# A change to a kernel

A Trainium2 kernel in raw Bass for eight cores. Each change is traced through the code before it is run; then its result is given, and at the end why.

## The inputs

From the reference program:

~~~python
kernel_name = 'mk_macaron_d1_jaxref_1024_bb3f45'
def setup_inputs(seed: int = 0):
    np.random.seed(seed)
    _w = jnp.asarray
    def _L0_attn_setup():
        import jax, jax.numpy as jnp
        import numpy as np
        B, S, E, H = (4, 4096, 1024, 16)
        D = E // H
        def _xavier(key, out_f, in_f):
            lim = float(np.sqrt(6.0 / (in_f + out_f)))
            return jax.random.uniform(key, (out_f, in_f), jnp.float32, -lim, lim)
        def _feature_map(t):
            return jax.nn.elu(t) + 1.0
        key = jax.random.key(seed)
        ks = jax.random.split(key, 9)
        x = jax.random.normal(ks[0], (B, S, E), jnp.float32)
        Wq = _xavier(ks[1], E, E)
        Wk = _xavier(ks[2], E, E)
        Wv = _xavier(ks[3], E, E)
        Wo = _xavier(ks[4], E, E)
        bq = jnp.zeros((E,), jnp.float32)
        bk = jnp.zeros((E,), jnp.float32)
        bv = jnp.zeros((E,), jnp.float32)
        bo = jnp.zeros((E,), jnp.float32)
        return {'x': x, 'Wq': Wq, 'bq': bq, 'Wk': Wk, 'bk': bk, 'Wv': Wv, 'bv': bv, 'Wo': Wo, 'bo': bo}
    _L0_attn_in = _L0_attn_setup()
    def _L0_ffn_setup():
        import jax, jax.numpy as jnp
        import numpy as np
        DIM = 1024
        MOE_HID = 512
        SHARED_HID = 2048
        N_EXPERTS = 16
        TOP_K = 2
        NORM_TOPK_PROB = True
        key = jax.random.key(seed)
        ks = jax.random.split(key, 9)
        s = 0.02
        x = jax.random.normal(ks[0], (2, 1024, DIM), dtype=jnp.float32)
        Wg = jax.random.normal(ks[1], (N_EXPERTS, DIM), dtype=jnp.float32) * s
        We_gate = jax.random.normal(ks[2], (N_EXPERTS, MOE_HID, DIM), dtype=jnp.float32) * s
        We_up = jax.random.normal(ks[3], (N_EXPERTS, MOE_HID, DIM), dtype=jnp.float32) * s
        We_down = jax.random.normal(ks[4], (N_EXPERTS, DIM, MOE_HID), dtype=jnp.float32) * s
        Ws_gate = jax.random.normal(ks[5], (SHARED_HID, DIM), dtype=jnp.float32) * s
        Ws_up = jax.random.normal(ks[6], (SHARED_HID, DIM), dtype=jnp.float32) * s
        Ws_down = jax.random.normal(ks[7], (DIM, SHARED_HID), dtype=jnp.float32) * s
        Wsg = jax.random.normal(ks[8], (1, DIM), dtype=jnp.float32) * s
        return {'x': x, 'Wg': Wg, 'We_gate': We_gate, 'We_up': We_up, 'We_down': We_down, 'Ws_gate': Ws_gate, 'Ws_up': Ws_up, 'Ws_down': Ws_down, 'Wsg': Wsg}
    _L0_ffn_in = _L0_ffn_setup()
    _d = {
        "L0_attn_x": _L0_attn_in["x"],
        "L0_attn_Wq": _L0_attn_in["Wq"],
        "L0_attn_bq": _L0_attn_in["bq"],
        "L0_attn_Wk": _L0_attn_in["Wk"],
        "L0_attn_bk": _L0_attn_in["bk"],
        "L0_attn_Wv": _L0_attn_in["Wv"],
        "L0_attn_bv": _L0_attn_in["bv"],
        "L0_attn_Wo": _L0_attn_in["Wo"],
        "L0_attn_bo": _L0_attn_in["bo"],
        "L0_ffn_Wg": _L0_ffn_in["Wg"],
        "L0_ffn_We_gate": _L0_ffn_in["We_gate"],
        "L0_ffn_We_up": _L0_ffn_in["We_up"],
        "L0_ffn_We_down": _L0_ffn_in["We_down"],
        "L0_ffn_Ws_gate": _L0_ffn_in["Ws_gate"],
        "L0_ffn_Ws_up": _L0_ffn_in["Ws_up"],
        "L0_ffn_Ws_down": _L0_ffn_in["Ws_down"],
        "L0_ffn_Wsg": _L0_ffn_in["Wsg"],
    }
    _x0 = _d["L0_attn_x"]
    _d["L0_attn_x"] = jax.random.normal(jax.random.fold_in(jax.random.key(seed), 1), (8, 2048, 1024), dtype=_x0.dtype)
    del _x0
    return _d
~~~

## The kernel

This version passes the check below. Parts that the changes do not touch are left out, as marked.

~~~python
import numpy as np
from contextlib import ExitStack
import concourse.bass as bass
import concourse.mybir as mybir
from concourse.bass_utils import run_bass_kernel_spmd
F32 = mybir.dt.float32
BF16 = mybir.dt.bfloat16
I32 = mybir.dt.int32
AF = mybir.ActivationFunctionType
ALU = mybir.AluOpType
AX = mybir.AxisListType
D = 1024
T = 2048
NTT = T // 128
# ... lines 15 to 24 left out
FFN1, FFN2 = 0, 1
NYP = (4, 8)
LN_F1, LN_AT, LN_F2 = 0, 1, 2
# ... lines 28 to 31 left out
class Plan:
    def __init__(self, lead, tail):
        self.units = []
        for m in lead.replace(" ", ""):
            if m == "S":
                i = sum(u[0] == "S" for u in self.units)
                self.units.append(("S", i // 4, i % 4))
            else:
                self.units.append(("R", sum(u[0] == "R" for u in self.units), 0))
        self.units += [("S", g, b) for g, b in tail]
        self.S = {(u[1], u[2]): n for n, u in enumerate(self.units) if u[0] == "S"}
        self.R = {u[1]: n for n, u in enumerate(self.units) if u[0] == "R"}
        self.first = {self.S[7, b]: self.S[6, b] for b in range(4)} if len(tail) == 8 else {}
        self.G0, self.D0, self.A0, self.hslot, self.cons = [], [], [], [], []
        g = d = a = i = 0
        for n, u in enumerate(self.units):
# ... lines 48 to 51 left out
            g += 2 if u[0] == "S" else 1
            i += u[0] == "S"
# ... lines 54 to 56 left out
            elif n not in self.first.values():
                self.cons += [("add", a + o + 1) for o in range(8)]
                d += 8
                a += 8
        if len(tail) == 8:
            for n, u in enumerate(self.units):
                if u[0] == "S" and u[1] >= 6:
                    self.hslot[n] = {(6, 0): 0, (6, 1): 1, (7, 0): 2, (7, 1): 3,
                                     (6, 2): 0, (7, 2): 2, (6, 3): 1, (7, 3): 3}[u[1], u[2]]
        self.n_g, self.n_d = g, d
        self.rows = {}
        for k in range(NR):
            self.rows.setdefault(self.R[max(k - 1, 0)] - 1, []).append(k)
P = [Plan("SSSS SSSS SS RRSRRSRRR SRSRRSRRSRRR SRSRRSRRSRRR SRRSRRRSRRRSRRRR SRRSRRRSRRRSRRRR",
          [(7, 0), (7, 1), (7, 2), (7, 3)]),
     Plan("SSSS SSSS SS RRS RRRS RRRS RRRS RRRS RRRS RRRS RRRS RRRS RRRS RRRS RRRS RRRRS RRRRS RRRR",
          [(6, 0), (6, 1), (7, 0), (7, 1), (6, 2), (7, 2), (6, 3), (7, 3)])]
NU = len(P[0].units)
N_G = P[0].n_g
# ... lines 76 to 85 stand in the diff
           **{(P[1].S[0, 1], j): [("ln", 12 + j)] for j in range(4)},
           (P[1].S[0, 2], 0): [("lg", 3)]},
}
for _b in range(3):
    for _j in range(4):
        AUX[FFN1].setdefault((P[0].S[0, _b], _j), []).append(("ln", 4 * _b + 4 + _j))
for _f in (FFN1, FFN2):
    AUX[_f][P[_f].S[1, 0], 3] = [("rank", 0)]
    AUX[_f][P[_f].S[1, 3], 1] = [("idx", 0)]
LG_UNIT = {FFN1: {P[0].S[0, b]: b for b in range(4)}, FFN2: {P[1].S[0, 0]: 2, P[1].S[0, 2]: 3}}
def build():
    nc = bass.Bass("TRN2", target_bir_lowering=False, dynamic_dma_scratch_size=SCRATCH)
    x_in = nc.dram_tensor("x_in", [T, D], F32, kind="ExternalInput")
    Wa = nc.dram_tensor("Wa", [4, 128, NC * D], F32, kind="ExternalInput")
    bq_c = nc.dram_tensor("bq_c", [128, NC], F32, kind="ExternalInput")
    b_r = nc.dram_tensor("b_r", [3, D], F32, kind="ExternalInput")
    wg_c = nc.dram_tensor("wg_c", [128, NC * 17], F32, kind="ExternalInput")
    We = [nc.dram_tensor(f"We{c}", [NEXP * 128, 4096], F32, kind="ExternalInput") for c in range(3)]
    Ws = nc.dram_tensor("Ws", [8 * 128, 6144], F32, kind="ExternalInput")
# ... lines 105 to 107 left out
    with ExitStack() as ctx:
# ... lines 109 to 115 left out
        def sem(name):
            return ctx.enter_context(nc.semaphore(name))
        x_sb = sb("x_sb", [128, NTT, D], F32)
# ... lines 119 to 148 left out
        wts = sb("wts", [128, 3, NTT], F32)
# ... lines 150 to 169 left out
        yp = [sb(f"yp{j}", [128, 2, D], F32, at) for j, at in enumerate(
# ... lines 171 to 200 left out
        pT6 = pb[6][:, :].bitcast(BF16)
        pT7 = pb[7][:, :].bitcast(BF16)
        s_x = [sem(f"x_loaded{t}") for t in range(NTT)]
        s_c = sem("bq_loaded")
        s_wg = sem("wg_loaded")
        s_x1 = [sem(f"xn1_stored{j}") for j in range(8)]
        s_x2 = [sem(f"xn2_stored{j}") for j in range(4)]
        s_w = [[sem(f"w{s}{c}_loaded") for c in range(3)] for s in range(NSTR)]
        s_sl = [sem(f"slab_loaded{c}") for c in range(3)]
        s_sl1 = [sem(f"slab1_loaded{c}") for c in range(3)]
        s_ga = [sem(f"rows_gathered{j}") for j in range(4)]
        s_sc = [sem(f"y_scattered{j}") for j in range(3)]
        s_yp = [sem(f"ypair_loaded{j}") for j in range(8)]
        s_wa = [sem(f"attn_w_loaded{j}") for j in range(4)]
        s_bk = [sem("k_bias_loaded"), sem("v_bias_loaded")]
        s_bo = sem("o_bias_loaded")
        s_out = [sem(f"out_stored{j}") for j in range(2)]
        p_set = sem("pool_consts")
# ... lines 219 to 224 stand in the diff
        e_ix = sem("slots_inverted")
        e_x = sem("rows_transposed")
        e_g = sem("gate_mm")
        e_u = sem("up_mm")
        e_h = sem("h_transposed")
        e_d = sem("down_mm")
        e_k = sem("k_mm")
        e_v = sem("v_mm")
        e_kv = sem("kv_mm")
        e_q = sem("q_mm")
        e_nm = sem("num_mm")
        e_ot = sem("o_transposed")
        e_wo = sem("wo_mm")
        a_sq = sem("std_done")
        a_xn = sem("xn_done")
        a_ln = sem("xnT_copied")
        a_tz = sem("tanh_z")
        a_td = sem("tanh_d")
# ... lines 243 to 249 left out
        a_ot = sem("oT_copied")
# ... lines 251 to 254 left out
        d_lc = sem("logits_copied")
        d_sig = sem("sig_done")
        d_g = sem("gate_steps")
        d_h = sem("h_done")
        d_ht = sem("hT_copied")
        d_ad = sem("x_plus_shared")
        d_c0 = sem("x_plus_first")
        d_cb = sem("x_plus_second")
        d_k = sem("k_features")
        d_kb = sem("kv_block_steps")
        d_ks = sem("k_sums")
        d_va = sem("v_bias_terms")
        d_q = sem("q_features")
        d_den = sem("den_steps")
        d_o = sem("o_scaled")
        d_at = sem("x_plus_attn")
        block = ctx.enter_context(nc.Block())
        NGATE = 50
        G_M, G_TH, G_WL, G_W, G_AB, G_IX = 12, 13, 25, 36, 43, 50
        CONSTS = 14
        def xcol(kc, t0, n):
            return xnT[:, kc, t0:t0 + n]
# ... lines 277 to 283 stand in the diff
            return 16 * (f * of_stream(k % NSTR) + k // NSTR + 1)
        def sl_count(f, g):
            return 16 * (f * 7 + (1 if g == 0 else g))
        def yp_count(f, t):
            return t // 4 + 1 if f == FFN1 else (4 if t % 8 < 4 else 0) + t // 8 + 1
        def slot(l, t):
            return t % 8 if l == LN_F1 else t % 4
        def xnd_stored(e, f):
            for sm in (s_x1, s_x2)[f]:
                e.wait_ge(sm, (32, 64)[f])
        def ln_bank(i):
            return pb[2 + i][:, :].bitcast(BF16) if i < 4 else pT6
        def ln_group(l, t):
            return [b for b, g in enumerate(LN_GROUPS[l]) if g[0] <= t < g[1]][0]
        def slab_of(f, g):
            return slab1 if g == 1 or (f == FFN2 and g == 7) else slab
        def hid(f, n, hc):
            j = P[f].hslot[n]
            return hTs[:, j, hc, :] if j < 2 else hTx[:, j - 2, hc, :]
        @block.tensor
        def _(e):
# ... lines 305 to 314 left out
            def logits(f, b):
                l = LN_F1 if f == FFN1 else LN_F2
                e.wait_ge(a_ln, l * NTT + 4 * b + 4)
                e.wait_ge(d_lc, f * 4 + b)
                bank = lg_bank(f, b)
                for t in range(4 * b, 4 * b + 4):
                    for kc in range(NC):
                        m = e.matmul(pb[bank][:, t * 17:(t + 1) * 17], xcol(kc, t * 128, 128), wg[:, kc, :],
                                     start=(kc == 0), stop=(kc == NC - 1))
                m.then_inc(e_lg, 1)
            def rank(f):
                e.wait_ge(d_g, f * NGATE + G_M)
                e.wait_ge(d_lc, f * 4 + 4)
# ... lines 328 to 334 left out
            def invert(f):
                e.wait_ge(d_g, f * NGATE + G_AB)
# ... lines 337 to 342 left out
            def aux(f, n, j):
                for kind, a in AUX[f].get((n, j), []):
                    if kind == "ln":
                        ln_tile(LN_F1 if f == FFN1 else LN_F2, a)
                    elif kind == "lg":
                        logits(f, a)
# ... lines 349 to 352 left out
            def rows_T(f, n):
                for k in P[f].rows.get(n, []):
# ... lines 355 to 362 left out
            def h_T(f, n):
                if n and P[f].units[n - 1][0] == "R":
# ... lines 365 to 367 left out
                    if k == 0:
                        e.wait_ge(d_g, f * NGATE + 44)
# ... lines 370 to 373 left out
            def down_s(f, n, o0, o1):
                if n < 0 or P[f].units[n][0] != "S" or n in P[f].first.values():
# ... lines 376 to 381 left out
                for o in range(o0, o1):
                    q = P[f].D0[n] + o
                    drained(f, q)
                    for i, p in enumerate(parts):
                        w = slab_of(f, P[f].units[p][1])
                        for hc in range(2):
                            m = e.matmul(pb[2 + q % 4][:, :],
                                         hid(f, p, hc)[:, (o // 2) * 128:(o // 2) * 128 + 128],
                                         w[:, 2, hc * 1024 + (o % 2) * 512: hc * 1024 + (o % 2) * 512 + 512],
                                         start=(i + hc == 0), stop=(p == n and hc == 1))
# ... lines 392 to 406 left out
            def slab_in(f, g, c):
                if g == 1:
                    e.wait_ge(s_sl1[c], 16 * (f + 1))
                elif f == FFN2 and g == 7:
# ... lines 411 to 413 left out
            def drained(f, q):
                if q >= 4:
                    who, cnt = P[f].cons[q - 4]
                    if who == "add":
                        e.wait_ge(d_ad, f * 256 + cnt)
                    else:
                        e.wait_ge(a_y, f * 2 * NR + cnt)
            def ffn(f):
                l = LN_F1 if f == FFN1 else LN_F2
                for n, (kind, a, b) in enumerate(P[f].units):
                    i = f * N_G + P[f].G0[n]
                    if kind == "S":
# ... lines 426 to 428 left out
                        for hc in range(2):
                            if b == 0 and hc == 0:
                                slab_in(f, a, 0)
                            e.wait_ge(a_sg, i + hc)
                            for kc in range(NC):
                                m = e.matmul(pb[0][:, :], w[:, 0, kc * 256 + hc * 128: kc * 256 + hc * 128 + 128],
                                             xcol(kc, b * 512, 512), start=(kc == 0), stop=(kc == NC - 1))
                            m.then_inc(e_g, 1)
                            if hc == 0:
                                h_T(f, n)
                            aux(f, n, 2 * hc)
                            down_s(f, n - 1, 4 * hc, 4 * hc + 2)
                            if b == 0 and hc == 0:
                                slab_in(f, a, 1)
                            e.wait_ge(d_h, i + hc)
                            for kc in range(NC):
                                m = e.matmul(pb[1][:, :], w[:, 1, kc * 256 + hc * 128: kc * 256 + hc * 128 + 128],
                                             xcol(kc, b * 512, 512), start=(kc == 0), stop=(kc == NC - 1))
                            m.then_inc(e_u, 1)
                            aux(f, n, 2 * hc + 1)
                            if hc == 0:
                                down_r(f, n - 1)
                            down_s(f, n - 1, 4 * hc + 2, 4 * hc + 4)
# ... lines 452 to 492 left out
            for t in range(NTT):
# ... lines 494 to 505 left out
                if t == 0:
                    e.wait_ge(s_wa[1], 16)
                    e.wait_ge(a_y, 2 * NR)
                    e.wait_ge(d_ad, 256)
# ... lines 510 to 546 left out
            def out_T(t):
                e.wait_ge(d_o, 3 * t + 3)
                if t:
                    e.wait_ge(a_ot, t)
                of = Ob[:, :, :].rearrange("p h c -> p (h c)")
                for kc in range(NC):
                    m = e.transpose(pT6[:, kc * 128:(kc + 1) * 128], of[:, kc * 128:(kc + 1) * 128], ident[:, :])
                m.then_inc(e_ot, 1)
            def proj(t):
                e.wait_ge(a_ot, t + 1)
                if t == 0:
                    e.wait_ge(s_wa[3], 16)
                for n in range(2):
                    if t:
                        e.wait_ge(d_at, 2 * t - 1 + n)
                    bank = (5, 7)[n]
                    for kc in range(NC):
                        m = e.matmul(pb[bank][:, :], OT[:, t % 2, kc, :], wo[:, kc, n * 512:(n + 1) * 512],
                                     start=(kc == 0), stop=(kc == NC - 1))
                    m.then_inc(e_wo, 1)
            for i in range(NC):
# ... lines 568 to 591 stand in the diff
        def _(e):
            def std(l, b):
                s = slice(*LN_GROUPS[l][b])
                e.wait_ge(d_mv, l * NTT + s.stop)
                e.activation(sd[:, s], mv[:, s, 1], AF.Sqrt,
                             bias=eps[:, :]).then_inc(a_sq, 1)
            def norm(l, t):
                i = l * NTT + t
                e.wait_ge(d_rs, LN_G0[l] + ln_group(l, t) + 1)
                if l == LN_F1 and t >= 8:
                    e.wait_ge(e_ln, i - 7)
                    e.wait_ge(s_x1[t % 8], 16)
                if l != LN_F1:
                    e.wait_ge(e_ln, i - 3)
                if l == LN_F2 and t >= 4:
                    e.wait_ge(s_x2[t % 4], 16 * (t // 4))
                e.activation(xn[slot(l, t)][:, :], x_sb[:, t, :], AF.Identity, bias=nb[:, t:t + 1],
                             scale=rs[:, t:t + 1]).then_inc(a_xn, 1)
            def ln_copy(l, t):
                i = l * NTT + t
                e.wait_ge(e_ln, i + 1)
                e.activation(xnT[:, :, t * 128:(t + 1) * 128], ln_bank(i).rearrange("p (c t) -> p c t", t=128),
                             AF.Copy).then_inc(a_ln, 1)
            def tanh_z(f, b):
                e.wait_ge(d_lc, f * 4 + b + 1)
                e.activation(thz[:, 4 * b:4 * b + 4], L17[:, 4 * b:4 * b + 4, 16], AF.Tanh,
                             scale=0.5).then_inc(a_tz, 1)
            def tanh_d(f):
                e.wait_ge(d_g, f * NGATE + G_TH)
                e.activation(thd[:, :], dm[:, :], AF.Tanh, scale=0.5).then_inc(a_td, 1)
            def aux(f, n, j):
                for kind, a in AUX[f].get((n, j), []):
                    if kind == "ln":
                        ln_copy(LN_F1 if f == FFN1 else LN_F2, a)
            def silu(i):
                e.wait_ge(e_g, i + 1)
                if i >= 2:
                    e.wait_ge(d_h, i - 1)
                e.activation(sg[:, i % 2, :], pb[0][:, :], AF.Silu).then_inc(a_sg, 1)
            def y_copy(f, n):
                if n >= 0 and P[f].units[n][0] == "R":
                    k = P[f].units[n][1]
                    if k >= 3:
                        e.wait_ge(s_sc[k % 3], 16 * (f * of_stream(k % 3) + k // 3))
                    for o in range(2):
                        q = P[f].D0[n] + o
# ... lines 638 to 643 stand in the diff
                    first = f == FFN1 and kind == "S" and a == 0
                    silu(i)
                    aux(f, n, 0)
                    if first and b < 3:
                        norm(LN_F1, 4 * b + 6)
                    if kind == "S":
                        aux(f, n, 1)
# ... lines 651 to 657 stand in the diff
                            tanh_z(f, LG_UNIT[f][n])
                        if a == 1 and b == 0:
                            tanh_d(f)
                    if first and b < 2:
                        std(LN_F1, b + 3)
                        norm(LN_F1, 4 * b + 8)
                        norm(LN_F1, 4 * b + 9)
                    if f == FFN2 and kind == "S" and a == 0 and b == 0:
                        for t in range(12, 16):
                            norm(LN_F2, t)
                    for k in P[f].rows.get(n, []):
                        e.wait_ge(e_x, f * NR + k + 1)
                        e.activation(xgT[:, k % 3, :, :].rearrange("p c t -> p (c t)"), pT6,
                                     AF.Copy).then_inc(a_xt, 1)
                    if f == FFN1 and kind == "S" and a == 7 and b == 3:
                        std(LN_AT, 0)
                        norm(LN_AT, 0)
                        norm(LN_AT, 1)
# ... lines 676 to 678 left out
            for b in range(2):
                std(LN_F1, b)
                for t in (2 * b, 2 * b + 1):
                    norm(LN_F1, t)
# ... lines 683 to 685 left out
            norm(LN_F1, 4)
            norm(LN_F1, 5)
# ... lines 688 to 690 left out
            for t in range(NTT):
# ... lines 692 to 699 left out
                for n in range(2):
# ... lines 701 to 703 left out
                    e.activation(Vp[t % 2][:, 8 * n:8 * n + 8, 0:64],
                                 pb[2 + n][:, :].rearrange("p (h c) -> p h c", c=64), AF.Copy).then_inc(a_v, 1)
                    if n == 0 and t + 1 < NTT:
                        ln_copy(LN_AT, t + 1)
                if t % 2 == 0 and t < 14:
                    std(LN_AT, t // 2 + 1)
                if t + 2 < NTT:
                    norm(LN_AT, t + 2)
            def q_act(i):
                if i >= 2:
                    e.wait_ge(d_q, i - 1)
                else:
                    e.wait_ge(e_kv, NTT)
                qc = i % NC
                e.wait_ge(e_q, i + 1)
                e.wait_ge(s_c, 16)
                e.activation(eq[:, i % 2, :], pb[i % 2][:, :], AF.Exp, bias=bqs[:, qc:qc + 1]).then_inc(a_eq, 1)
                e.activation(rq[:, i % 2, :], pb[i % 2][:, :], AF.Relu, bias=bqs[:, qc:qc + 1]).then_inc(a_rq, 1)
            for i in range(NC):
                q_act(i)
            for t in range(NTT):
# ... lines 725 to 730 stand in the diff
                if t >= 2:
                    e.wait_ge(e_wo, 2 * (t - 1))
                e.activation(OT[:, t % 2, :, :].rearrange("p c t -> p (c t)"), pT6, AF.Copy).then_inc(a_ot, 1)
                if t in (10, 14):
# ... lines 735 to 742 stand in the diff
            y_copy(FFN2, NU - 1)
        @block.vector
        def _(e):
            def stats(l, t):
                i = l * NTT + t
                if l == LN_F1:
                    e.wait_ge(s_x[t], 16)
                if l == LN_AT:
                    e.wait_ge(d_cb, t + 1)
                if l == LN_F2:
                    e.wait_ge(d_at, 2 * t + 2)
                if i >= 4:
                    e.wait_ge(d_mv, i - 3)
                for c in range(2):
                    e.bn_stats(bst[:, t % 4, 6 * c:6 * c + 6], x_sb[:, t, c * 512:(c + 1) * 512]).then_inc(d_st, 1)
                e.wait_ge(d_st, 2 * i + 2)
                if l and t == 0:
                    e.wait_ge(a_sq, LN_G0[l])
# ... lines 761 to 771 left out
            def logits_copy(f, b):
                e.wait_ge(e_lg, f * 4 + b + 1)
                if f:
                    e.wait_ge(d_g, NGATE)
                    e.wait_ge(a_tz, 4)
                e.tensor_copy(L17[:, 4 * b:4 * b + 4, :].rearrange("p t e -> p (t e)"),
                              lg_ap(lg_bank(f, b), b)).then_inc(d_lc, 1)
            def sig(f, b):
                e.wait_ge(a_tz, f * 4 + b + 1)
                if f:
                    e.wait_ge(d_ad, 256)
                e.tensor_scalar(wts[:, 2, 4 * b:4 * b + 4], thz[:, 4 * b:4 * b + 4], 0.25, 0.25,
                                op0=ALU.mult, op1=ALU.add).then_inc(d_sig, 1)
# ... lines 785 to 789 left out
            def top_first(f):
                g = f * NGATE
                e.wait_ge(d_lc, f * 4 + 4)
# ... lines 793 to 803 left out
                e.scalar_tensor_tensor(gt1[:, :, :], oh1[:, :, :], -1e30, Lg, op0=ALU.mult, op1=ALU.add
                                       ).then_inc(d_g, 1)
            def top_second(f):
                g = f * NGATE
# ... lines 808 to 818 left out
                e.tensor_tensor(M[:, :, :], oh1[:, :, :], oh2[:, :, :], op=ALU.add).then_inc(d_g, 1)
# ... lines 820 to 827 left out
            def weight_rows(f):
                g = f * NGATE
                e.wait_ge(e_rk, f + 1)
                e.wait_ge(d_g, g + 13)
                e.tensor_scalar(cnt, pb[7][:, 256:272], 1.0 / 128, 0.49609375, op0=ALU.mult, op1=ALU.add
                                ).then_inc(d_g, 1)
                e.wait_ge(d_g, g + 14)
                e.tensor_scalar(cnt, cnt, BIG, None, op0=ALU.add).then_inc(d_g, 1)
# ... lines 836 to 843 left out
                e.scalar_tensor_tensor(st, cnt, -1.0, end, op0=ALU.mult, op1=ALU.add).then_inc(d_g, 1)
# ... lines 845 to 849 left out
                e.tensor_scalar(wf, ej, 128.0, pcol[:, :], op0=ALU.mult, op1=ALU.add).then_inc(d_g, 1)
                e.tensor_tensor(m3[:, :, 1:16], e3[:, :, 1:16], e3[:, :, 0:15], op=ALU.is_equal).then_inc(d_g, 1)
                e.wait_ge(d_g, g + 23)
                e.scalar_tensor_tensor(w3[:, :, 1:16], m3[:, :, 1:16], 4096.0, w3[:, :, 1:16],
                                       op0=ALU.mult, op1=ALU.add).then_inc(d_g, 1)
# ... lines 855 to 858 left out
            def slots(f):
                g = f * NGATE
                rkp = pb[7][:, 0:256].rearrange("p (t e) -> p t e", e=16)
                e.wait_ge(d_g, g + 25)
                e.scalar_tensor_tensor(gt2[:, :, :], bass.AP(gv, 16, [[64, 128], [0, 16], [1, 16]]), 128.0, rkp,
                                       op0=ALU.mult, op1=ALU.add).then_inc(d_g, 1)
# ... lines 865 to 872 left out
            def split_slots(f):
                g = f * NGATE
                e.wait_ge(d_g, g + 30)
                e.tensor_scalar(tl, sl, 1.0 / 128, -0.49609375, op0=ALU.mult, op1=ALU.add).then_inc(d_g, 1)
                e.wait_ge(d_g, g + 31)
                e.tensor_scalar(tl, tl, BIG, None, op0=ALU.add).then_inc(d_g, 1)
# ... lines 879 to 881 left out
                e.scalar_tensor_tensor(rr, tl, -128.0, sl, op0=ALU.mult, op1=ALU.add).then_inc(d_g, 1)
                e.wait_ge(a_td, f + 1)
                if f:
                    e.wait_ge(d_cb, NTT)
                e.tensor_scalar(wts[:, 0, :], thd[:, :], 0.25, 0.25, op0=ALU.mult, op1=ALU.add).then_inc(d_g, 1)
                e.tensor_scalar(wts[:, 1, :], thd[:, :], -0.25, 0.25, op0=ALU.mult, op1=ALU.add).then_inc(d_g, 1)
            def tile_hot(f):
                g = f * NGATE
# ... lines 890 to 893 left out
            def tile_fields(f):
                g = f * NGATE
# ... lines 896 to 901 left out
            def row_hot(f, q):
                g = f * NGATE
# ... lines 904 to 908 left out
            def indices(f):
                g = f * NGATE
# ... lines 911 to 916 left out
                e.scalar_tensor_tensor(tk, ixs[:, 0, :], 128.0, ixs[:, 1, :], op0=ALU.mult, op1=ALU.add
                                       ).then_inc(d_g, 1)
                e.wait_ge(d_g, g + 46)
                e.scalar_tensor_tensor(tk, tk, -128.0, em, op0=ALU.add, op1=ALU.add).then_inc(d_g, 1)
# ... lines 921 to 925 left out
                e.scalar_tensor_tensor(em, ixs[:, 2, :], 2048.0, tk, op0=ALU.mult, op1=ALU.add).then_inc(d_g, 1)
                e.wait_ge(d_g, g + 49)
                e.tensor_copy(sca[:, :], em).then_inc(d_g, 1)
            def gate_point(f, n, p):
                if n == P[f].S[0, 3] and p == 4:
                    top_first(f)
                if n == P[f].S[1, 0] and p == 1:
                    top_second(f)
                if n == P[f].S[1, 1]:
# ... lines 935 to 940 left out
                if n == P[f].S[1, 2]:
# ... lines 942 to 947 left out
                if n == P[f].S[1, 3]:
                    if p == 0:
                        row_hot(f, 3)
                    if p == 3:
                        indices(f)
            added = [{}, {}]
            mixed = [0, 0]
            def tail_point(f, n, p):
                for t in COMBINE[f].get((n, p), []):
                    combine(f, t)
                    if f == FFN1:
                        stats(LN_AT, t)
                    if f == FFN1 and t == 1:
                        scales(LN_AT, 0)
            def add_shared(f, n, o0, o1):
                if n < 0 or P[f].units[n][0] != "S" or n in P[f].first.values():
                    return
                kind, a, b = P[f].units[n]
                if o0 == 0:
                    if a:
                        e.wait_ge(d_ad, added[f][b])
                        if mixed[f]:
                            e.wait_ge(d_cb, mixed[f])
                    else:
                        e.wait_ge(d_sig, f * 4 + b + 1)
                        if f:
                            e.wait_ge(d_at, 8 * b + 8)
                            e.wait_ge(a_xn, 2 * NTT + 4 * b + 4)
                        else:
                            e.wait_ge(a_xn, 4 * b + 4)
                for o in range(o0, o1):
                    t = 4 * b + o // 2
                    q = P[f].D0[n] + o
                    xs = x_sb[:, t, (o % 2) * 512:(o % 2) * 512 + 512]
                    e.wait_ge(e_d, f * N_D + q + 1)
                    e.scalar_tensor_tensor(xs, pb[2 + q % 4][:, :], wts[:, 2, t:t + 1], xs,
                                           op0=ALU.mult, op1=ALU.add).then_inc(d_ad, 1)
# ... lines 985 to 990 stand in the diff
                e.scalar_tensor_tensor(x_sb[:, t, :], yp[t % NYP[f]][:, 0, :], wts[:, 0, t:t + 1], x_sb[:, t, :],
                                       op0=ALU.mult, op1=ALU.add).then_inc(d_c0, 1)
                e.wait_ge(d_c0, i + 1)
                e.scalar_tensor_tensor(x_sb[:, t, :], yp[t % NYP[f]][:, 1, :], wts[:, 1, t:t + 1], x_sb[:, t, :],
                                       op0=ALU.mult, op1=ALU.add).then_inc(d_cb, 1)
                mixed[f] = i + 1
            def hT_copy(f, n):
                if n >= 0 and P[f].units[n][0] == "R":
                    k = P[f].units[n][1]
                    e.wait_ge(e_h, f * NR + k + 1)
                    e.tensor_copy(hT_r[:, :, :].rearrange("p c t -> p (c t)"), pT7[:, 0:512]).then_inc(d_ht, 1)
            def hidden(f, n, hc):
                i = f * N_G + P[f].G0[n]
                e.wait_ge(a_sg, i + hc + 1)
                e.wait_ge(e_u, i + hc + 1)
                dst = hid(f, n, hc) if P[f].units[n][0] == "S" else h_r[:, :]
                e.tensor_tensor(dst, sg[:, (i + hc) % 2, :], pb[1][:, :], op=ALU.mult).then_inc(d_h, 1)
            def ffn(f):
                for n, (kind, a, b) in enumerate(P[f].units):
# ... lines 1010 to 1017 left out
                    if n in LG_UNIT[f] and not (f == FFN2 and LG_UNIT[f][n] == 2):
                        logits_copy(f, LG_UNIT[f][n])
                    hidden(f, n, 0)
                    if f == FFN1 and a == 0 and b < 2:
                        stats(LN_F1, 4 * b + 8)
                        stats(LN_F1, 4 * b + 9)
                    gate_point(f, n, 1)
                    add_shared(f, n - 1, 2, 4)
                    gate_point(f, n, 2)
                    tail_point(f, n, 2)
                    add_shared(f, n - 1, 4, 6)
                    if n in LG_UNIT[f] and f == FFN2 and LG_UNIT[f][n] == 2:
                        logits_copy(f, LG_UNIT[f][n])
                    hidden(f, n, 1)
                    gate_point(f, n, 3)
                    add_shared(f, n - 1, 6, 8)
                    if n in LG_UNIT[f]:
                        sig(f, LG_UNIT[f][n])
                    if f == FFN1 and a == 0 and b < 2:
                        stats(LN_F1, 4 * b + 10)
                        stats(LN_F1, 4 * b + 11)
# ... lines 1039 to 1047 stand in the diff
                    stats(LN_F1, t)
                scales(LN_F1, b)
            ffn(FFN1)
            for t in range(NTT):
                for n in range(2):
                    j = 2 * t + n
                    e.wait_ge(a_ek, j + 1)
                    if t >= 2:
                        e.wait_ge(e_kv, t - 1)
                    else:
                        e.wait_ge(e_d, N_D)
                    e.scalar_tensor_tensor(Ks[:, t % 2, n * 512:(n + 1) * 512], ek[:, n, :], 1.0, pb[n][:, :],
                                           op0=ALU.min, op1=ALU.max).then_inc(d_k, 1)
                for c in range(t + 3, min(t + 4, NTT)):
                    combine(FFN1, c)
                    stats(LN_AT, c)
                if t % 2 == 0 and t < 14:
                    scales(LN_AT, t // 2 + 1)
            e.memset(KVb[:, :, :], 0.0).then_inc(d_kb, 1)
            e.wait_ge(d_kb, 1)
            e.wait_ge(e_kv, NTT)
            def q_feat(i):
# ... lines 1070 to 1073 left out
                if blk < 2 and qc == 0:
                    e.wait_ge(d_cb, NTT)
                e.scalar_tensor_tensor(QT[blk % 2][:, qc, :], eq[:, i % 2, :], 1.0, rq[:, i % 2, :],
                                       op0=ALU.min, op1=ALU.add).then_inc(d_q, 1)
            def kv_block(j):
# ... lines 1079 to 1092 left out
                for hh in range(2):
                    r = slice(64 * hh, 64 * hh + 64)
                    e.tensor_tensor(KVb[r, p0:p0 + n, 65 * hh:65 * hh + 64], src[r, :, 65 * hh:65 * hh + 64],
                                    vadd[r, p0:p0 + n, :], op=ALU.add).then_inc(d_kb, 1)
            e.wait_ge(s_bk[1], 16)
            for i in range(NC):
                if i < 3:
                    kv_block(i)
                q_feat(i)
            for t in range(NTT):
                e.wait_ge(e_nm, t + 1)
                dn = den[:, t % 2, :]
                for j, n in enumerate((6, 6, 4)):
                    src = pb[2 + j][:, 0:n * 65].rearrange("p (a c) -> p a c", c=65)
                    e.tensor_scalar(den[:, t % 2, 6 * j:6 * j + n], src[:, :, 64], Z_EPS, None, op0=ALU.add
                                    ).then_inc(d_den, 1)
                e.wait_ge(d_den, 4 * t + 3)
                e.reciprocal(dn, dn).then_inc(d_den, 1)
                e.wait_ge(d_den, 4 * t + 4)
                if t:
                    e.wait_ge(e_ot, t)
                for j, n in enumerate((6, 6, 4)):
                    src = pb[2 + j][:, 0:n * 65].rearrange("p (a c) -> p a c", c=65)
# ... lines 1116 to 1121 stand in the diff
                if t:
                    for n in range(2):
                        xs = x_sb[:, t - 1, n * 512:(n + 1) * 512]
                        e.wait_ge(p_bo, t)
                        e.wait_ge(e_wo, 2 * (t - 1) + n + 1)
                        e.tensor_tensor(xs, xs, pb[(5, 7)[n]][:, :], op=ALU.add).then_inc(d_at, 1)
                    stats(LN_F2, t - 1)
# ... lines 1129 to 1135 stand in the diff
                e.wait_ge(p_bo, NTT)
                e.wait_ge(e_wo, 2 * (NTT - 1) + n + 1)
                e.tensor_tensor(xs, xs, pb[(5, 7)[n]][:, :], op=ALU.add).then_inc(d_at, 1)
            stats(LN_F2, NTT - 1)
            scales(LN_F2, 3)
            ffn(FFN2)
        @block.gpsimd
        def _(e):
            r_w = e.to_reg(NEXP * 128 - 1)
            r_x = e.to_reg(T - 1)
            r_y = e.to_reg(2 * T - 1)
            def shared(dst, sems, g, c):
                e.dma_start(dst[:, c, :], Ws[g * 128:(g + 1) * 128, c * 2048:(c + 1) * 2048]).then_inc(sems[c], 16)
            e.dma_start(wg[:, :, :].rearrange("p c g -> p (c g)"), wg_c[:, :]).then_inc(s_wg, 16)
            shared(slab, s_sl, 0, 0)
            e.memset(ident[:, :], 0.0).then_inc(p_set, 1)
            e.memset(upper[:, :], 1.0).then_inc(p_set, 1)
            e.memset(ones[:, :], 1.0).then_inc(p_set, 1)
            e.memset(tri[:, :, :], 1.0).then_inc(p_set, 1)
# ... lines 1155 to 1205 left out
            def next_shared(f, n, c):
                if n < 0 or P[f].units[n][0] != "S" or P[f].units[n][2] != 3 or P[f].units[n][1] in ((1, 7), (1, 6, 7))[f]:
# ... lines 1208 to 1214 left out
            def ffn(f):
                for n, (kind, a, b) in enumerate(P[f].units):
# ... lines 1217 to 1222 left out
                    if kind == "S" and a == 1 and b == 1:
                        e.wait_ge(d_g, f * NGATE + G_WL)
                        for c in range(3):
                            weights(f, 1, c)
                    if kind == "S" and a == 1 and b == 3:
                        e.wait_ge(d_g, f * NGATE + G_IX)
# ... lines 1229 to 1233 left out
                    if kind == "S" and a == 2 and b == 0:
                        e.wait_ge(e_d, f * N_D + P[f].D0[P[f].S[1, 3]] + 8)
# ... lines 1236 to 1247 left out
                    if n and P[f].units[n - 1][0] == "R":
# ... lines 1249 to 1252 left out
                        if f == FFN2 and k == NR - 1:
# ... lines 1254 to 1268 left out
            def add_o_bias(t):
                e.wait_ge(a_xn, NTT + t + 1)
                e.tensor_tensor(x_sb[:, t, :], x_sb[:, t, :], bor[:, :], op=ALU.add).then_inc(p_bo, 1)
            ffn(FFN1)
            bias_rows()
            e.wait_ge(s_yp[3], 32 * yp_count(FFN1, 3))
            attn_w(wk, 0)
            attn_w(wv, 1)
            v_ones()
            attn_w(wq, 2)
            e.wait_ge(s_bo, 16)
            for t in range(12):
                add_o_bias(t)
            e.wait_ge(d_cb, NTT)
            attn_w(wo, 3)
            for t in range(12, NTT):
                add_o_bias(t)
            e.wait_ge(e_kv, NTT)
            for c in range(3):
                shared(slab, s_sl, 0, c)
            for c in range(3):
                shared(slab1, s_sl1, 1, c)
            e.wait_ge(e_wo, 2 * NTT)
# ... lines 1292 to 1297 stand in the diff
        def _(e):
            e.dma_start(bqs[:, :], bq_c[:, :]).then_inc(s_c, 16)
            def store_xn(l, t):
                e.wait_ge(a_xn, l * NTT + t + 1)
                e.dma_start(xnd[t * 128:(t + 1) * 128, :], xn[slot(l, t)][:, :]).then_inc((s_x1 if l == LN_F1 else s_x2)[slot(l, t)], 16)
            def load_pair(f, t):
                if t == 0:
                    for j in range(3):
                        e.wait_ge(s_sc[j], 16 * of_stream(j) * (f + 1))
                if f == FFN1 and t == 4:
                    e.wait_ge(s_wa[1], 16)
                if t >= NYP[f]:
                    e.wait_ge(d_cb, f * NTT + t - NYP[f] + 1)
                for k in range(2):
                    e.dma_start(yp[t % NYP[f]][:, k, :], ypair[k * T + t * 128:k * T + (t + 1) * 128, :]
                                ).then_inc(s_yp[t % NYP[f]], 16)
            for t in range(NTT):
                e.dma_start(x_sb[:, t, :], x_in[t * 128:(t + 1) * 128, :]).then_inc(s_x[t], 16)
            for t in range(NTT):
# ... lines 1317 to 1319 left out
            for t in range(NTT):
                store_xn(LN_F2, t)
            def store_out(b):
                for t in range(4 * b, 4 * b + 4):
                    e.wait_ge(d_cb, NTT + t + 1)
                    e.wait_ge(d_ad, 256 + P[FFN2].A0[P[FFN2].S[7, b]] + 2 * (t % 4) + 2)
                    e.dma_start(out[t * 128:(t + 1) * 128, :], x_sb[:, t, :]).then_inc(s_out[t % 2], 16)
            for t in range(12):
                load_pair(FFN2, t)
            store_out(0)
            for t in range(12, 16):
                load_pair(FFN2, t)
# ... lines 1332 to 1358 left out
    for core in range(8):
# ... lines 1360 to 1369 left out
~~~

## The check

Each version is built for the chip and then run in the instruction-level simulator with its race detector on. The run must end, and the outputs must be finite and agree with the reference within bounds. A version can fail by a data race, a semaphore race, a deadlock, NaN or inf, wrong values, a read of memory that it has not written, or a refusal by the build. The simulator fills memory that was never written with NaN and refuses most reads of bytes that still belong to an earlier tile.

## Change 1, to the kernel above

~~~diff
--- before.py
+++ after.py
@@ -76,10 +76,13 @@
 N_D = P[0].n_d
 COMBINE = [
     {(P[0].S[7, 2], 4): [0], (P[0].S[7, 3], 2): [1], (P[0].S[7, 3], 4): [2]},
-    {(P[1].S[7, 0], 4): [0], (P[1].S[7, 1], 2): [1], (P[1].S[7, 1], 4): [2, 3], (P[1].S[6, 2], 2): [4],
-     (P[1].S[6, 2], 4): [5, 6], (P[1].S[7, 2], 4): [7, 8], (P[1].S[6, 3], 2): [9], (P[1].S[6, 3], 4): [10, 11],
-     (P[1].S[7, 3], 4): [12, 13]},
+    {(P[1].S[7, 1], 4): [0, 1], (P[1].S[6, 2], 2): [2], (P[1].S[6, 2], 4): [3], (P[1].S[7, 2], 2): [4, 5, 6],
+     (P[1].S[7, 2], 4): [7, 8, 9], (P[1].S[6, 3], 2): [10], (P[1].S[6, 3], 4): [11],
+     (P[1].S[7, 3], 2): [12, 13], (P[1].S[7, 3], 4): [14, 15]},
 ]
+SCALE = {(P[1].S[7, 1], 0): [0, 1], (P[1].S[7, 1], 1): [2, 3], (P[1].S[6, 2], 0): [4, 5], (P[1].S[6, 2], 1): [6, 7],
+         (P[1].S[7, 2], 0): [8, 9], (P[1].S[7, 2], 1): [10], (P[1].S[6, 3], 0): [11], (P[1].S[6, 3], 1): [12, 13],
+         (P[1].S[7, 3], 0): [14, 15]}
 AUX = {
     FFN1: {(P[0].S[0, b], 0): [("lg", b)] for b in range(4)},
     FFN2: {(P[1].S[0, 0], 0): [("ln", 10)], (P[1].S[0, 0], 1): [("ln", 11)], (P[1].S[0, 0], 2): [("lg", 2)],
@@ -219,6 +222,8 @@
         p_at = sem("attn_rows_set")
         p_xg = sem("rows_zeroed")
         p_bo = sem("o_bias_added")
+        p_mx = sem("pair_summed")
+        a_mx = sem("pair_scaled")
         e_ln = sem("xn_transposed")
         e_lg = sem("logits_done")
         e_rk = sem("ranks_done")
@@ -277,7 +282,7 @@
         def lg_ap(bank, b):
             return pb[bank][:, b * 68:(b + 1) * 68]
         def lg_bank(f, b):
-            return 6 if f == FFN2 and b < 2 else 7
+            return (6, 0, 7, 7)[b] if f == FFN2 else 7
         def of_stream(j):
             return len(range(j, NR, NSTR))
         def sw(f, k):
@@ -568,24 +573,27 @@
                 q_mm(i)
             for t in range(NTT):
                 num(t)
+                if t in (10, 14):
+                    e.wait_ge(a_ot, t)
+                    logits(FFN2, (t - 10) // 4)
                 if t < 12:
                     q_mm(8 + 2 * t)
                     q_mm(9 + 2 * t)
                 if t >= 6:
                     e.wait_ge(a_ot, t)
+                    if t == 10:
+                        e.wait_ge(d_lc, 5)
                     ln_tile(LN_F2, t - 6)
                 if t:
                     proj(t - 1)
                 if t >= 6:
                     e.wait_ge(a_ln, 2 * NTT + t - 5)
-                if t in (10, 14):
-                    logits(FFN2, (t - 10) // 4)
-                    e.wait_ge(d_lc, 5 + (t - 10) // 4)
                 out_T(t)
             proj(NTT - 1)
             e.wait_ge(d_at, 2 * NTT)
             e.wait_ge(d_o, 3 * NTT)
             e.wait_ge(a_rq, 32)
+            e.wait_ge(d_lc, 6)
             ffn(FFN2)
             down_s(FFN2, NU - 1, 0, 8)
         @block.scalar
@@ -638,6 +646,13 @@
                         e.wait_ge(e_d, f * N_D + q + 1)
                         e.activation(y[k % 3][:, o * 512:(o + 1) * 512], pb[2 + q % 4][:, :],
                                      AF.Copy).then_inc(a_y, 1)
+            def scale_pairs(f, n, hc):
+                for t in SCALE.get((n, hc), []) if f == FFN2 else []:
+                    e.wait_ge(s_yp[t % NYP[f]], 32 * yp_count(f, t))
+                    e.wait_ge(d_g, f * NGATE + G_W)
+                    for k in range(2):
+                        e.activation(yp[t % NYP[f]][:, k, :], yp[t % NYP[f]][:, k, :], AF.Copy,
+                                     scale=wts[:, k, t:t + 1]).then_inc(a_mx, 1)
             def ffn(f):
                 for n, (kind, a, b) in enumerate(P[f].units):
                     i = f * N_G + P[f].G0[n]
@@ -651,7 +666,9 @@
                         if first and b < 3:
                             norm(LN_F1, 4 * b + 7)
                         y_copy(f, n - 1)
+                        scale_pairs(f, n, 0)
                         silu(i + 1)
+                        scale_pairs(f, n, 1)
                         aux(f, n, 2)
                         aux(f, n, 3)
                         if n in LG_UNIT[f]:
@@ -725,6 +742,8 @@
                 if t < 12:
                     q_act(8 + 2 * t)
                     q_act(9 + 2 * t)
+                if t >= 5:
+                    norm(LN_F2, t - 5)
                 if t >= 6:
                     ln_copy(LN_F2, t - 6)
                 e.wait_ge(e_ot, t + 1)
@@ -735,8 +754,6 @@
                     tanh_z(FFN2, (t - 10) // 4)
                 if t % 4 == 0 and t:
                     std(LN_F2, t // 4 - 1)
-                if t >= 5:
-                    norm(LN_F2, t - 5)
             norm(LN_F2, 11)
             std(LN_F2, 3)
             ffn(FFN2)
@@ -985,6 +1002,12 @@
                 added[f][b] = f * 256 + P[f].A0[n] + o1
             def combine(f, t):
                 i = f * NTT + t
+                if f == FFN2:
+                    e.wait_ge(p_mx, t + 1)
+                    e.wait_ge(d_ad, added[f][t // 4])
+                    e.tensor_tensor(x_sb[:, t, :], x_sb[:, t, :], yp[t % NYP[f]][:, 0, :], op=ALU.add).then_inc(d_cb, 1)
+                    mixed[f] = i + 1
+                    return
                 e.wait_ge(s_yp[t % NYP[f]], 32 * yp_count(f, t))
                 e.wait_ge(d_ad, added[f][t // 4])
                 e.wait_ge(d_g, f * NGATE + G_W)
@@ -1039,9 +1062,6 @@
                         scales(LN_F1, b + 3)
                     gate_point(f, n, 4)
                     tail_point(f, n, 4)
-                if f == FFN2:
-                    combine(f, 14)
-                    combine(f, 15)
                 add_shared(f, NU - 1, 0, 8)
             for b in range(3):
                 for t in range(*LN_GROUPS[LN_F1][b]):
@@ -1116,6 +1136,8 @@
                     e.tensor_tensor(Ob[:, 6 * j:6 * j + n, :], src[:, :, 0:64],
                                     bass.AP(den, (t % 2) * 16 + 6 * j, [[32, 128], [1, n], [0, 64]]), op=ALU.mult
                                     ).then_inc(d_o, 1)
+                if t in (10, 14):
+                    logits_copy(FFN2, (t - 10) // 4)
                 if t < 12:
                     q_feat(8 + 2 * t)
                     q_feat(9 + 2 * t)
@@ -1129,7 +1151,6 @@
                 if t % 4 == 0 and t:
                     scales(LN_F2, t // 4 - 1)
                 if t in (10, 14):
-                    logits_copy(FFN2, (t - 10) // 4)
                     sig(FFN2, (t - 10) // 4)
             for n in range(2):
                 xs = x_sb[:, NTT - 1, n * 512:(n + 1) * 512]
@@ -1292,6 +1313,10 @@
             for c in range(3):
                 e.dma_start(wst[0][:, c, :], We[c][0:128, :]).then_inc(s_w[0][c], 16)
             ffn(FFN2)
+            for t in range(NTT):
+                pair = yp[t % NYP[FFN2]]
+                e.wait_ge(a_mx, 2 * t + 2)
+                e.tensor_tensor(pair[:, 0, :], pair[:, 0, :], pair[:, 1, :], op=ALU.add).then_inc(p_mx, 1)
             for j in range(3):
                 e.wait_ge(s_sc[j], 32 * of_stream(j))
         @block.sync
~~~

### Trace

1. Hunks in order.
 - COMBINE[FFN2] is rescheduled; new table SCALE gives units and half-steps for tile scaling.
 - New semaphores p_mx and a_mx.
 - `lg_bank` for FFN2 becomes (6, 0, 7, 7), so b=1 moves from bank 6 to bank 0.
 - PE attention loop: logits moves up behind `num(t)`, a d_lc wait sits before `ln_tile` at t=10, and `d_lc >= 6` sits before `ffn(FFN2)`.
 - ACT: new `scale_pairs` scales yp[t%8] halves in place from wts; it is called around `silu(i + 1)`.
 - ACT attention loop: `norm(LN_F2, t - 5)` moves ahead of `ln_copy`.
 - DVE `combine` for FFN2 becomes one add of yp half 0 into x_sb; combines 14 and 15 leave the end of `ffn`.
 - DVE attention loop: `logits_copy` moves ahead of `q_feat`; `sig` stays.
 - Pool: after `ffn(FFN2)` it sums pair halves for t=0..15, incrementing p_mx.

2. Logits b=0, t=10: is bank 6 free? `e.wait_ge(a_ot, t)` means OT copies 0..9 have read pT6. At t=9 PE already waited a_ln >= 2*16+9-5 = 36, so ln_copy(3) has read it too. The next writer is `ln_tile(LN_F2, 4)`, behind `e.wait_ge(d_lc, 5)`; the DVE copy of logits 0 makes d_lc 5. Closed by that wait.

3. Logits b=1, t=14, bank 0: columns 4*17=68 to 136 match `lg_ap` (b*68 = 68). The last Q chunk in bank 0 is i=30, issued at t=11. ACT reads it in q_act(30) ahead of OT copy 11, and PE waits a_ot >= 14. The Trainium skill calls the ScalarE queue strict FIFO, and the waits inside `num` and `q_mm` are left out, so this rests partly on unseen lines. It shows no fault in the printed ones. After it, `e.wait_ge(d_lc, 6)` precedes the first gate matmul into bank 0. Its a_ln need is 32+4+4 = 40, met by ln_copy(7) at ACT t=13.

4. Does moving norm or logits_copy make a cycle? ACT at t=9 runs norm(4), which needs scales group 1, issued by DVE at t=8 after stats(7); that needs proj(7) at PE t=8, which needs OT copy 7. All precede. Its e_ln need is 36-3 = 33, ln_tile 0 at PE t=6. At t=13 norm(8) needs scales(2) from DVE t=12. DVE `logits_copy` at t=10 needs e_lg 5; PE issues logits right after num(10), and its needs (a_ot 10, a_ln 36) come from ACT t=9. No cycle.

5. Scaling operands. yp is SBUF, so Pool may add it; the per-partition scale wts[:, k, t] is [128, 1]. wts rows 0 and 1 are written in `split_slots`, gate steps 35 and 36, and `e.wait_ge(d_g, f * NGATE + G_W)` (86) covers them. The pair load is covered by s_yp: for t=0 the count is 4+0+1 = 5, or 160; four FFN1 uses give 128, plus 32. Closed. Pool waits a_mx >= 2t+2, both halves of tile t, because SCALE lists 0..15 ascending. The DVE add waits p_mx >= t+1.

6. Reuse of yp slots: `load_pair` for t >= 8 waits d_cb >= 16+t-7, which is combine(t-8); that combine waited p_mx, which waited a_mx. So ACT, Pool and DVE are all done with the slot. Ordered.

7. Deadlock in the tail order (6,0),(6,1),(7,0),(7,1),(6,2),(7,2),(6,3),(7,3)?
 - Scale 0,1 at (7,1) half 0; combine 0,1 at (7,1) point 4.
 - Scale 8,9 at (7,2) half 0 need combines 0,1, two units earlier.
 - Scale 12 at (6,3) half 1 needs load 12, which follows `store_out(0)` (combine 3 at (6,2), shared adds of block 0 in (7,1)) and combine 4 at (7,2) point 2. All earlier.
 - Scale 14,15 at (7,3) half 0 need combines 6,7 in (7,2). Combines 14,15 come at point 4 of (7,3).
 Pool's loop starts only after its `ffn`; some of its lines are left out, but printed tail branches there carry no wait on combine. No cycle appears.

8. x_sb on DVE: who orders combine against `add_shared`, both read-modify-writing x_sb? `combine` waits `d_ad >= added[f][t // 4]`, which covers adds already issued. The opposite direction is only
`if mixed[f]: e.wait_ge(d_cb, mixed[f])`
inside `if o0 == 0`. So a combine issued in the middle of a unit must touch a tile whose adds in that unit are already issued, or another block.
 Checking each entry:
 - (7,1) point 4, tiles 0,1: the adds of (7,0) for o=0..7 come before point 4. Fine.
 - (6,2) point 2, tile 2: the unit before is (7,1), block 1; different tiles. Point 4, tile 3: same.
 - (7,2) point 2, tiles 4,5,6, and point 4, tiles 7,8,9: the unit before is (6,2), which is in `first.values()`, so `add_shared` returns. Tiles 8,9 are combined before their adds, and those adds start in (6,3) at o0=0 with mixed = 16+9+1 = 26, so the wait covers combine 9. Fine.
 - (6,3) point 2, tile 10: the unit before is (7,2), not in `first.values()` (those are the group 6 units). Its adds cover block 2, t = 8 + o//2. At point 2 the calls with o 0..3 have been made, tiles 8 and 9.
 
9. Follow (6,3) on DVE as printed: `add_shared(f, n - 1, 2, 4)`, gate_point 2, `tail_point(f, n, 2)`, then `add_shared(f, n - 1, 4, 6)`. The tail point issues combine(10): `e.tensor_tensor(x_sb[:, t, :], ...).then_inc(d_cb, 1)`, which makes d_cb 27. The next call has o0=4, so no d_cb wait. For o=4, t = 8+2 = 10, and it waits only `e_d >= ...+q+1`, then reads and writes x_sb[:, 10, 0:512]; o=5 takes the other half.
 Could the e_d wait order it? The down matmul waits on hid data, a bank drain through d_ad, and slabs; for these counts none printed depends on combine 10. The d_ad increments from o=2,3 precede combine 10.
 Does the engine order it? The Trainium skill warns that VectorE's drain does not make a same-engine read-after-write safe, having measured stale tails without a semaphore; this kernel puts such a wait between its own dependent steps (`e.wait_ge(d_c0, i + 1)`). The old table had tile 9 at that point, already added through o=3, with 10 and 11 at point 4. So this slip is new: a write of x_sb[10] by combine and a read and write by the next add, with nothing between.

10. Remaining entries: (6,3) point 4, tile 11, all adds issued. (7,3) point 2, tiles 12,13, and point 4, tiles 14,15: the unit before is (6,3), skipped, and the final `add_shared(f, NU - 1, 0, 8)` starts at o0=0 with mixed = 32. Fine. The stores wait both d_cb and d_ad for each tile.

11. Weighing: banks, operands, yp hand-offs and waits close on the printed lines. One fault stands, independent of timing: in unit (6,3) tile 10's combine and its shared add on VectorE are unordered, because the d_cb wait is made only at o0=0. The forecast is that the race detector reports x_sb tile 10. The values would probably come right without it, and a detector that trusted VectorE's own order would be the only way through.

Verdict before the run: it fails with a data race (chance of passing: 7 in 100).

### Result

The version failed with a data race.

~~~text
RaceCondition: Single-core race (core 0)
READ(x_sb_43) without proper synchronization with prior op WRITE(x_sb_43) which is DVE instruction #1353, but this READ is only synchronized with DVE instructions through #1352.
Prior Instruction I-16623 : DVE TensorTensor out=[dt.float32@x_sb_43_set+10240:[[16384, 128], [1, 1024]]] in=[dt.float32@x_sb_43_set+10240:[[16384, 128], [1, 1024]], dt.float32@yp2_102_set:[[2048, 128], [1, 1024]]] op=AluOpType.add  update:S[x_plus_second]++1
Current Instruction I-16625 : DVE TensorScalarPtr out=[dt.float32@x_sb_43_set+10240:[[16384, 128], [1, 512]]] in=[dt.float32@pb4_set:[[512, 128], [1, 512]], dt.float32@wts_73_set+42:[[48, 128], [1, 1]], dt.float32@x_sb_43_set+10240:[[16384, 128], [1, 512]]] op0=AluOpType.mult reverse0=False op1=AluOpType.add reverse1=False apply_transpose=False is_tensor_scalar_addr=False is_scalar_tensor_tensor=True is_tensor_tensor_scan=False negate_second_output=False  update:S[x_plus_shared]++1
~~~

## Trying a fix

Step 9 found this fault. Offset 10240 is tile 10 of `x_sb`; `wts` offset 42 is row 2, tile 10. I-16623 is combine 10, DVE #1353; I-16625 is the shared add for o=4, synchronized only through #1352. Parts starting above o0=0 need the missing `d_cb` wait.

~~~diff
--- before.py
+++ after.py
@@ -993,4 +993,6 @@
                         else:
                             e.wait_ge(a_xn, 4 * b + 4)
+                elif mixed[f]:
+                    e.wait_ge(d_cb, mixed[f])
                 for o in range(o0, o1):
                     t = 4 * b + o // 2
~~~

Before o=4 and o=5 VectorE now waits for `d_cb` to reach 16 + 10 + 1 = 27, which combine 10 supplies. The same wait covers every later part of a unit, in both FFNs. It asks only for combines already issued on that queue, so it adds no cycle. Tiles 11 to 15 and the last stores lie behind the old stop and could still hide a fault, though their counts and slot reuse close on the printed lines. Chance of passing: 90 in 100.

The patched version passed the check.

The pass confirms that the added `d_cb` wait closes the reported pair, and it shows no second fault behind it; the patched version was not run on a chip. The patch cures the fault and keeps the new schedule. It orders somewhat more than the fault needs: calls above o0=0 also wait for combines on other tiles, as in (6,2), where tile 2 combines between adds to block 1. No other printed place needs mending.

## Why change 1 failed

The deciding rule is the message's: a DVE read of bytes that an earlier DVE instruction wrote needs proper synchronization with that write. Before the change that tile combined at point 4, after all its adds of that unit, so the wait at `o0 == 0` sufficed. The Trainium skill agrees that VectorE's drain does not make a same-engine read safe, but its stale reads were of a [P, 1] statistic and a tile's tail; this read takes the head, so harm on a chip is unclear (not run).

The trace in hindsight. The forecast was right, and steps 8 and 9 decided it.

Steps 3 and 7 leaned partly on left-out lines, as they say. The patched version keeps the new bank 0, the hand-off of pairs through `a_mx` and `p_mx`, and the tail order, so the check found no fault in what steps 2 to 7 and 10 examined. The trace named no second fault, and the run showed none.

To carry over. When in-place updates of a tile are rescheduled between partial calls that also update it, check for each new position that a later partial call on the same tile waits for it, not only the first call of the unit.
